# A change to a kernel

A Trainium2 kernel in raw Bass. Each change is traced through the code before it is run; then its result is given, and at the end why.

## The inputs

The reference program's inputs, by name, type and shape:

~~~text
x: float32 [16, 64, 64, 64]
L0_conv_wq: float32 [64, 64, 1, 1]
L0_conv_q_gamma: float32 [64]
L0_conv_q_beta: float32 [64]
L0_conv_q_mean: float32 [64]
L0_conv_q_var: float32 [64]
L0_conv_wk: float32 [64, 64, 3, 3]
L0_conv_k_gamma: float32 [64]
L0_conv_k_beta: float32 [64]
L0_conv_k_mean: float32 [64]
L0_conv_k_var: float32 [64]
L0_conv_wv: float32 [64, 64, 1, 1]
L0_conv_v_gamma: float32 [64]
L0_conv_v_beta: float32 [64]
L0_conv_v_mean: float32 [64]
L0_conv_v_var: float32 [64]
L0_conv_pos_h: float32 [64, 3, 1]
L0_conv_pos_w: float32 [64, 1, 3]
L0_conv_o_gamma: float32 [64]
L0_conv_o_beta: float32 [64]
L0_conv_o_mean: float32 [64]
L0_conv_o_var: float32 [64]
L1_conv_Wg: float32 [32, 64]
L1_conv_bg: float32 [32]
L1_conv_Wt: float32 [32, 64]
L1_conv_bt: float32 [32]
L1_conv_Wp: float32 [32, 64]
L1_conv_bp: float32 [32]
L1_conv_Ww: float32 [64, 32]
L1_conv_bw: float32 [64]
~~~

## The kernel

This version passes the check below. Parts that the changes do not touch are left out, as marked.

~~~python
from contextlib import ExitStack
import numpy as np
import concourse.bass as bass
from concourse import mybir
F32 = mybir.dt.float32
F16 = mybir.dt.float16
F32R = mybir.dt.float32r
ALU = mybir.AluOpType
ACT = mybir.ActivationFunctionType
AX_X = mybir.AxisListType.X
B, C, H, W = 16, 64, 64, 64
HW = H * W
K = 3
TAPS = K * K
HEADS = C // 8
CPH = C // HEADS
CI = 32
EPS = 1e-5
P = 128
PAIRS = B // 2
HP, WP = H + 2, W + 2
CH = 512
CHUNKS = HW // CH
CR = CH // W
QT = 1024
QUARTERS = HW // QT
QR = QT // W
GP = QT // 8
SPLIT = 4096.0
AV_RING = 9
MT = HW // P
STEPS = -(-MT // 3)
SUMS = STEPS - 1
ZRING = SUMS // 2
PRING = MT // 2
def layer0_attention(nc, x, consts, x1):
    with ExitStack() as ctx:
        def sb(name, shape, dt=F32):
            return ctx.enter_context(nc.sbuf_tensor(name, shape, dt))
        def sem(name):
            return ctx.enter_context(nc.semaphore(name))
# ... lines 42 to 59 left out
        spare = sb("spare", [P, 8])
# ... lines 61 to 75 left out
        ps = ctx.enter_context(nc.psum_tensor("psa", [P, 8, CH], F32))
        SPREAD, CONV = 2, 5
# ... lines 78 to 102 left out
        loads = [(wk, "wk"), (wq, "wq"), (wv, "wv"), (headsum, "headsum"), (sel_f, "sel"),
                 (bn, "bn"), (posh, "pos_h"), (posw, "pos_w")]
        block = ctx.enter_context(nc.Block())
        def steps(eng, step):
            with eng.Fori(0, PAIRS // 2 - 1) as d:
                for par in range(2):
                    with eng.Fori(0, QUARTERS) as u:
                        step(d * 2 + par, par, u, True)
            for par in range(2):
                with eng.Fori(0, QUARTERS) as u:
                    step(PAIRS - 2 + par, par, u, par == 0)
        @block.sync
        def _(sp):
            def load(hf, pair, c):
                for half, row in ((slice(0, C), 0), (slice(C, P), 1)):
                    sp.dma_start(xw[half, hf:hf + 1], x_pairs[:, bass.ds(pair, 1), :, bass.ds(c * CR + row, CR + 1), :])\
                        .then_inc(x_in[hf], 16)
            def load_next(n, pair, u, wrap):
                for hf in range(2):
                    sp.wait_ge(conv_done, 3 * (n + hf + 1))
                    if wrap:
                        load(hf, pair + 1, hf)
                    else:
                        load(hf, pair, 2 * u + 2 + hf)
            for dst, name in loads:
                sp.dma_start(dst[:], consts[name]).then_inc(const_in, 16)
            for hf in range(2):
                load(hf, 0, hf)
            with sp.Fori(0, QUARTERS - 1) as u:
                load_next(2 * u, 0, u, False)
            load_next(CHUNKS - 2, 0, 0, True)
            def step(pair, u, wrap, conv):
                g = pair * QUARTERS + u
                if conv:
                    load_next(CHUNKS + 2 * g, pair + 1, u, wrap)
                for hf in range(2):
                    sp.wait_ge(xo_ready, 2 + 2 * g + hf + 1)
                    sp.dma_start(x1_rows[:, bass.ds(pair, 1), bass.ds((u * 2 + hf) * CH, CH)],
                                 xo[:, hf:hf + 1, :]).then_inc(xo_free[hf], 16)
            with sp.Fori(0, PAIRS - 2) as pair:
                with sp.Fori(0, QUARTERS - 1) as u:
                    step(pair, u, False, True)
                step(pair, QUARTERS - 1, True, True)
            with sp.Fori(0, QUARTERS - 1) as u:
                step(PAIRS - 2, u, False, True)
            step(PAIRS - 2, QUARTERS - 1, False, False)
            with sp.Fori(0, QUARTERS) as u:
                step(PAIRS - 1, u, False, False)
            for hf in range(2):
                sp.wait_ge(xo_free[hf], 16 + 16 * B * CHUNKS // 4)
        @block.vector
        def _(dve):
            nc.vector.memset(kp[:], 0.0).then_inc(zeroed, 1)
            nc.vector.memset(vp[:], 0.0).then_inc(zeroed, 1)
            dve.wait_ge(const_in, 16 * len(loads))
            nc.vector.tensor_scalar(sel[:], sel_f[:], 1.0 / SPLIT, None, ALU.mult).then_inc(sel_ready, 1)
            nc.vector.tensor_scalar(veps[:], bn[:, 3, :], EPS, None, ALU.add).then_inc(bn_step, 1)
            dve.wait_ge(root_ready, 1)
            nc.vector.reciprocal(quot[:], root[:]).then_inc(bn_step, 1)
            dve.wait_ge(bn_step, 2)
            nc.vector.tensor_tensor(quot[:], quot[:], veps[:], ALU.mult).then_inc(bn_step, 1)
            dve.wait_ge(bn_step, 3)
            nc.vector.tensor_tensor(root2[:], quot[:], root[:], ALU.add).then_inc(bn_step, 1)
            dve.wait_ge(bn_step, 4)
            nc.vector.reciprocal(rinv[:], root2[:]).then_inc(bn_step, 1)
# ... lines 168 to 172 left out
            dve.wait_ge(bn_step, 7)
            nc.vector.tensor_tensor(shift[:], bn[:, 1, :], mi[:], ALU.subtract).then_inc(bn_step, 1)
            for i in range(K):
                nc.vector.tensor_scalar(pos[:, i, :], posw[:], posh[:, i:i + 1], None,
                                        ALU.add).then_inc(bn_step, 1)
            dve.wait_ge(bn_step, 8 + K)
            logits = ps[:, 0:3, :].rearrange("p a b -> p (a b)")[:, 0:TAPS * GP].rearrange(
                "p (t n) -> p t n", t=TAPS)
            halves = [slice(h * GP // 2, (h + 1) * GP // 2) for h in range(2)]
            def over_taps(a, h):
                return a[:, halves[h]].rearrange("p (o n) -> p o n", o=1).broadcast_to([P, TAPS, GP // 2])
            def step(pair, par, u, conv):
                g = pair * QUARTERS + u
                dve.wait_ge(conv_free, 3 + 3 * CHUNKS * (pair + 1))
                for t in range(TAPS):
                    dy, dx = t // K, t % K
                    dve.wait_ge(prod_free, TAPS * g + t + 1)
                    nc.vector.scalar_tensor_tensor(
# ... lines 191 to 193 left out
                        in1=q[:, par, bass.ds(u * QT, QT)].rearrange("p (a b) -> p a b", b=W),
                        op0=ALU.add, op1=ALU.mult).then_inc(prod_ready, 1)
                dve.wait_ge(prod_free, 3 + TAPS * (g + 1))
                for h in range(2):
                    nc.vector.tensor_reduce(lmax[:, halves[h]], logits[:, :, halves[h]].rearrange(
                        "p t n -> p n t"), AX_X, ALU.max).then_inc(max_ready, 1)
                for h in range(2):
                    dve.wait_ge(max_ready, 2 * g + h + 1)
                    nc.vector.tensor_tensor(lsub[:, :, halves[h]], logits[:, :, halves[h]],
                                            over_taps(lmax, h), ALU.subtract).then_inc(sub_ready, 1)
                for h in range(2):
                    dve.wait_ge(exp_ready, 2 * g + h + 1)
                    nc.vector.tensor_reduce(lsum[:, halves[h]], attn[:, :, halves[h]].rearrange(
                        "p t n -> p n t"), AX_X, ALU.add).then_inc(sum_ready, 1)
                for h in range(2):
                    dve.wait_ge(sum_ready, 2 * g + h + 1)
# ... lines 210 to 214 left out
                for h in range(2):
                    dve.wait_ge(hi_ready, 2 * g + h + 1)
                    nc.vector.scalar_tensor_tensor(out=attn_lo[:, :, halves[h]], in0=attn[:, :, halves[h]],
                                                   scalar=SPLIT, in1=attn_hi[:, :, halves[h]],
                                                   op0=ALU.mult, op1=ALU.subtract).then_inc(lo_ready, 1)
                for hf in range(2):
                    for t in range(TAPS):
# ... lines 222 to 231 left out
        @block.scalar
        def _(act):
            def evacuate(n, j, par, c):
                dst = [q[:, par, bass.ds(c * CH, CH)].rearrange("p (a b) -> p a b", b=W),
                       kp[:, par, bass.ds(c * CR + 1, CR), 1:W + 1],
                       vp[:, par, bass.ds(c * CR + 1, CR), 1:W + 1]][j]
                act.wait_ge(conv_done, 3 * n + j + 1)
                nc.scalar.activation(dst, ps[:, CONV + j, :].rearrange("p (a b) -> p a b", b=W),
                                     [ACT.Relu, ACT.Relu, ACT.Identity][j], bias=shift[:, j:j + 1],
                                     scale=inv[:, j:j + 1]).then_inc(conv_free, 1)
            act.wait_ge(bn_step, 1)
            nc.scalar.activation(root[:], veps[:], ACT.Sqrt).then_inc(root_ready, 1)
            act.wait_ge(bn_step, 8)
            act.wait_ge(zeroed, 2)
            nc.scalar.activation(root[:], mi[:], ACT.Exp).then_inc(root_ready, 1)
            with act.Fori(0, QUARTERS) as u:
                for hf in range(2):
                    for j in range(3):
                        evacuate(2 * u + hf, j, 0, 2 * u + hf)
            halves = [slice(h * GP // 2, (h + 1) * GP // 2) for h in range(2)]
            def step(pair, par, u, conv):
                g = pair * QUARTERS + u
                def next_pair(hf, js):
                    if conv:
                        for j in js:
                            evacuate(CHUNKS + 2 * g + hf, j, 1 - par, 2 * u + hf)
                act.wait_ge(av_ready, 3 + TAPS * CHUNKS * pair)
                next_pair(0, [0])
                for h in range(2):
                    act.wait_ge(sub_ready, 2 * g + h + 1)
                    nc.scalar.activation(attn[:, :, halves[h]], lsub[:, :, halves[h]],
                                         ACT.Exp).then_inc(exp_ready, 1)
                next_pair(0, [1, 2])
                for h in range(2):
                    act.wait_ge(attn_ready, 2 * g + h + 1)
                    nc.scalar.activation(attn_hi[:, :, halves[h]], attn[:, :, halves[h]], ACT.Copy,
                                         scale=SPLIT).then_inc(hi_ready, 1)
                next_pair(1, [0, 1, 2])
                for hf in range(2):
                    n = g * 2 + hf
                    act.wait_ge(av_free, AV_RING + TAPS * (n + 1))
                    act.wait_ge(xo_free[hf], 16 * (g + 1))
                    nc.scalar.activation(xo[:, hf, :], acc[:, hf, :], ACT.Relu, bias=shift[:, 3:4],
                                         scale=inv[:, 3:4]).then_inc(xo_ready, 1)
            steps(act, step)
        @block.gpsimd
        def _(pool):
            for i, (s, n) in enumerate([(conv_free, 3), (prod_free, 3), (av_ready, 3), (av_free, AV_RING),
                                        (xo_free[0], 16), (xo_free[1], 16), (xo_ready, 2)]):
                nc.gpsimd.memset(spare[:, i:i + 1], 0.0).then_inc(s, n)
            with pool.Fori(0, B * CHUNKS // 4) as g:
                for hf in range(2):
                    n = g * 2 + hf
                    for t in range(1, TAPS):
                        pool.wait_ge(av_ready, 3 + TAPS * n + t + 1)
                        if t == 1:
                            pool.wait_ge(xo_ready, n + 1)
                            first = av[:, (hf * TAPS) % AV_RING, :]
                        else:
                            pool.wait_ge(av_free, AV_RING + TAPS * n + t)
                            first = acc[:, hf, :]
                        nc.gpsimd.tensor_tensor(acc[:, hf, :], first, av[:, (hf * TAPS + t) % AV_RING, :],
                                                ALU.add).then_inc(av_free, 2 if t == 1 else 1)
        @block.tensor
        def _(pe):
            PIECES = [(0, 0)] + [(1, s) for s in range(2 * K)] + [(2, 0)]
            def pieces(m, hf, which):
                for piece in which:
                    j, s = PIECES[piece]
                    if piece == 0:
                        pe.wait_ge(x_in[hf], 32 * (m + 1))
                    if s == 0:
                        pe.wait_ge(conv_free, 3 * (2 * m + hf) + j + 1)
                    row, col = (s // K, s % K) if j == 1 else (1, 1)
                    w = [wq[:], wk[:, s, :], wv[:]][j]
                    last = j != 1 or s == 2 * K - 1
                    for i in range(2):
                        mm = nc.tensor.matmul(ps[C * i:C * i + C, CONV + j, :].rearrange("p (a b) -> p a b", b=W),
                                              w, xw[:, hf, i, row:row + CR, col:col + W],
                                              start=(s == 0), stop=last)
                    if last:
                        mm.then_inc(conv_done, 1)
            pe.wait_ge(const_in, 16 * len(loads))
            pe.wait_ge(sel_ready, 1)
            with pe.Fori(0, QUARTERS) as u:
                for hf in range(2):
                    pieces(u, hf, range(8))
            def step(pair, par, u, conv):
                g = pair * QUARTERS + u
                todo = [(hf, piece) for hf in range(2) for piece in range(8)] if conv else []
                def fill(n):
                    for _ in range(min(n, len(todo))):
                        hf, piece = todo.pop(0)
                        pieces(QUARTERS + g, hf, [piece])
                for t in range(TAPS):
                    pe.wait_ge(prod_ready, TAPS * g + t + 1)
                    for s in range(2):
                        for j in range(4):
                            mm = nc.tensor.matmul(
                                ps[32 * j:32 * j + 32, t // 4, (t % 4) * GP:(t % 4 + 1) * GP],
                                headsum[:, s, :], prod[:, t % 3, (2 * j + s) * GP:(2 * j + s + 1) * GP],
                                start=(s == 0), stop=(s == 1))
                    mm.then_inc(prod_free, 1)
                    if t in (0, 1, 3, 4, 6, 7):
                        fill(1)
                fill(8)
                pe.wait_ge(lo_ready, 2 * (g + 1))
                for hf in range(2):
                    for t in range(TAPS):
                        a = (g * 2 + hf) * TAPS + t
                        pe.wait_ge(av_ready, a + 1)
                        for i in range(4):
                            out = ps[:, SPREAD + t % 3, i * GP:(i + 1) * GP]
                            grp = 4 * hf + i
                            nc.tensor.matmul(out, sel[:, grp, :], attn_hi[:, t, :], start=True, stop=False)
                            mm = nc.tensor.matmul(out, sel[:, grp, :], attn_lo[:, t, :], start=False, stop=True)
                        mm.then_inc(spread_done, 1)
                        if hf == 0 and t in (2, 6):
                            fill(1)
            steps(pe, step)
def layer1_attention(nc, x1, consts, out):
    with ExitStack() as ctx:
        def sb(name, shape, dt=F32):
            return ctx.enter_context(nc.sbuf_tensor(name, shape, dt))
        def sem(name):
            return ctx.enter_context(nc.semaphore(name))
        KR = 3 * CI
        w_theta = sb("w_theta", [P, 2, P])
        w_phi = sb("w_phi", [P, 2, P])
        w_out = sb("w_out", [P, 2, P])
        ident = sb("ident", [P, P])
        bias = sb("bias", [P, 2])
        bw = sb("bw", [P, 1])
        spare = sb("spare1", [P, 9])
        xb = sb("xb", [P, 2, HW])
        th = sb("th", [P, 2, HW], F32R)
        ph = sb("ph", [P, 2, HW], F32R)
        th_stage = sb("th_stage", [P, CH], F32R)
        gs = sb("gs", [P, HW])
        gt = sb("gt", [P, 2, MT, CI])
        ones = sb("ones", [P, CI])
        prob = sb("prob", [P, PRING, CH])
        psum3 = sb("psum3", [P, ZRING, CH])
        tmax = sb("tmax", [P, 4, CHUNKS])
        nmax = sb("nmax", [P, 4])
        ysb = sb("ysb", [P, CH])
        rz = sb("rz", [P, CH])
        yn = sb("yn", [P, CH])
        osb = sb("osb", [P, CH])
        ps = ctx.enter_context(nc.psum_tensor("psb", [P, 8, CH], F32))
        YB, MISC = 6, 7
        const_in = sem("const1_in")
        set_up = sem("set_up")
        ones_set = sem("ones_set")
        xb_in = [sem("xb_in0"), sem("xb_in1")]
        theta_mm = sem("theta_mm")
        phi_mm = sem("phi_mm")
        theta_hi = sem("theta_hi")
        phi_hi = sem("phi_hi")
        theta_lo = sem("theta_lo")
        phi_lo = sem("phi_lo")
        gt_ready = sem("gt_ready")
        staged = sem("staged")
        max_mm = sem("max_mm")
        max_free = sem("max_free")
        nmax_ready = sem("nmax_ready")
        row_mm = sem("row_mm")
        row_ready = sem("row_ready")
        score_mm = sem("score_mm")
        exp_done = sem("exp_done")
# ... lines 402 to 405 left out
        out_mm = sem("out_mm")
        rz_ready = sem("rz_ready")
        yn_ready = sem("yn_ready")
        o_ready = sem("o_ready")
        o_stored = sem("o_stored")
        xb_rows = x1.rearrange("(p i) c n -> (i c) p n", i=2)
        loads = [(w_theta, "w_theta"), (w_phi, "w_phi"), (w_out, "w_out"), (ident, "ident"),
                 (bias, "bias"), (bw, "bw")]
        QUADS = B // 4
        block = ctx.enter_context(nc.Block())
        MAX_SLOTS = [3] * (STEPS - 3) + [4, 4, 0]
        SLOT0 = [sum(MAX_SLOTS[:s]) for s in range(STEPS)]
        assert sum(MAX_SLOTS) == 32
        def images(eng, body, peeled=1):
            with eng.Fori(0, QUADS) as quad:
                for j in range(4):
                    b = quad * 4 + j
                    body(j, 0, b, quad)
                    with eng.Fori(1, CHUNKS - peeled) as c:
                        body(j, c, b, quad)
                    for c in range(CHUNKS - peeled, CHUNKS):
                        body(j, c, b, quad)
        def is_last(c):
            return isinstance(c, int) and c == CHUNKS - 1
        def is_first(c):
            return isinstance(c, int) and c == 0
        @block.sync
        def _(sp):
            for dst, name in loads:
                sp.dma_start(dst[:], consts[name]).then_inc(const_in, 16)
            def load(slot, pair):
                sp.dma_start(xb[:, slot:slot + 1, :], xb_rows[:, bass.ds(pair, 1), :]).then_inc(xb_in[slot], 16)
            def quad_stores(quad, last):
                for j in range(4):
                    with sp.Fori(0, CHUNKS) as c:
                        b = quad * 4 + j
                        r = C * (j % 2)
                        sp.wait_ge(o_ready, b * CHUNKS + c + 1)
                        sp.dma_start(out[bass.ds(b, 1), :, bass.ds(c * CH, CH)].rearrange("b c n -> c b n"),
                                     osb[r:r + C, :].rearrange("p (o n) -> p o n", o=1)).then_inc(o_stored, 16)
                    if j == 1:
                        load(0, 0 if last else quad * 2 + 2)
                    if j == 3 and not last:
                        load(1, quad * 2 + 3)
            load(0, 0)
            load(1, 1)
            with sp.Fori(0, QUADS - 1) as quad:
                quad_stores(quad, False)
            quad_stores(QUADS - 1, True)
            sp.wait_ge(o_stored, 16 + 16 * B * CHUNKS)
            sp.wait_ge(xb_in[0], 16 * (QUADS + 1))
        @block.gpsimd
        def _(pool):
            nc.gpsimd.memset(ones[:], 0.0).then_inc(ones_set, 1)
            pool.wait_ge(ones_set, 1)
            nc.gpsimd.memset(ones[:, 0:1], 1.0).then_inc(ones_set, 1)
            pool.wait_ge(ones_set, 2)
            nc.gpsimd.memset(ph[KR:KR + 1, 1, :].bitcast(F32), 1.0).then_inc(set_up, 1)
            pool.wait_ge(set_up, 2)
            nc.gpsimd.memset(spare[:, 0:1], 0.0).then_inc(max_free, 4)
            nc.gpsimd.memset(spare[:, 1:2], 0.0).then_inc(exp_done, 2)
            nc.gpsimd.memset(spare[:, 2:3], 0.0).then_inc(pv_done, STEPS)
            nc.gpsimd.memset(spare[:, 8:9], 0.0).then_inc(z_ready, SUMS)
            nc.gpsimd.memset(spare[:, 3:4], 0.0).then_inc(phi_lo, 2)
            nc.gpsimd.memset(spare[:, 4:5], 0.0).then_inc(y_ready, 1)
            nc.gpsimd.memset(spare[:, 5:6], 0.0).then_inc(yn_ready, 1)
            nc.gpsimd.memset(spare[:, 6:7], 0.0).then_inc(out_mm, 1)
            nc.gpsimd.memset(spare[:, 7:8], 0.0).then_inc(o_stored, 16)
            def step(g, t):
                n = t // 3
                dst = psum3[:, n % ZRING, :]
                if n >= ZRING:
                    pool.wait_ge(pv_done, STEPS + STEPS * g + (n - ZRING + 1) + 1)
                else:
                    pool.wait_ge(pv_done, STEPS * g + (n + SUMS - ZRING + 1) + 1)
                pool.wait_ge(exp_done, 2 + MT * g + t + 2)
                nc.gpsimd.tensor_tensor(dst, prob[:, t % PRING, :], prob[:, (t + 1) % PRING, :],
                                        ALU.add).then_inc(pair_added, 1)
                pool.wait_ge(exp_done, 2 + MT * g + t + 3)
                pool.wait_ge(pair_added, SUMS * g + n + 1)
                nc.gpsimd.tensor_tensor(dst, dst, prob[:, (t + 2) % PRING, :], ALU.add).then_inc(z_ready, 1)
            with pool.Fori(0, B * CHUNKS) as g:
                for n in range(SUMS):
                    step(g, 3 * n)
        def pe_theta(n, j, c, bank=MISC):
            return nc.tensor.matmul(ps[0:KR, bank, :], w_theta[:, j % 2, 0:KR],
                                    xb[:, (j // 2) % 2, bass.ds(c * CH, CH)],
                                    start=True, stop=True).then_inc(theta_mm, 1)
        def pe_phi(n, j, c, bank=MISC):
            return nc.tensor.matmul(ps[:, bank, :], w_phi[:, j % 2, :],
                                    xb[:, (j // 2) % 2, bass.ds(c * CH, CH)],
                                    start=True, stop=True).then_inc(phi_mm, 1)
        @block.tensor
        def _(pe):
            def max_slot(k, m, buf, projected=None):
                if k == 0:
                    pe.wait_ge(staged, m + 1)
                if projected is not None and k == 28:
                    pe.wait_ge(phi_lo, projected)
                pe.wait_ge(max_free, 32 * m + k + 1)
                nc.tensor.matmul(ps[:, 2 + k % 4, :], th_stage[0:KR, (k % 4) * P:(k % 4 + 1) * P],
                                 ph[0:KR, buf, (k // 4) * CH:(k // 4 + 1) * CH],
                                 start=True, stop=True).then_inc(max_mm, 1)
            def max_row(m):
                pe.wait_ge(nmax_ready, m + 1)
                for i in range(4):
                    mm = nc.tensor.matmul(ps[KR:KR + 1, MISC, i * P:(i + 1) * P], nmax[:, i:i + 1],
                                          ident[:], start=True, stop=True)
                mm.then_inc(row_mm, 1)
            pe.wait_ge(const_in, 16 * len(loads))
            pe.wait_ge(xb_in[0], 16)
            pe.wait_ge(set_up, 2)
            with pe.Fori(0, CHUNKS // 2) as cc:
                for par in range(2):
                    c = 2 * cc + par
                    pe.wait_ge(phi_lo, 1 + c)
                    pe_theta(c, 0, c, 2 * par)
                    pe_phi(c, 0, c, 2 * par + 1)
            pe.wait_ge(phi_lo, 2 + CHUNKS)
            pe.wait_ge(phi_hi, 2 * CHUNKS)
            for k in range(32):
                max_slot(k, 0, 0)
            max_row(0)
            def body(j, c, b, quad):
                g = b * CHUNKS + c
                cur, nxt = j % 2, (j + 1) % 2
                jn = (j + 1) % 4
                mbuf = nxt if is_last(c) else cur
                projected = 2 + CHUNKS * (b + 2) if is_last(c) else None
                def weighted_sum(s):
                    tiles = range(3 * s, min(3 * s + 3, MT))
                    pe.wait_ge(exp_done, 2 + MT * g + tiles[-1] + 1)
                    if s == 0:
                        pe.wait_ge(gt_ready, b + 1)
                        pe.wait_ge(y_ready, 1 + g)
                    for t in tiles:
                        mm = nc.tensor.matmul(ps[CI * (t % 3):CI * (t % 3) + CI, YB, :], gt[:, cur, t, :],
                                              prob[:, t % PRING, :], start=(t < 3), stop=(t >= MT - 3))
                    zs = []
                    if s >= 1:
                        pe.wait_ge(z_ready, SUMS + SUMS * g + s)
                        zs.append(psum3[:, (s - 1) % ZRING, :])
                    if s == STEPS - 1:
                        zs += [prob[:, t % PRING, :] for t in tiles]
                    for i, z in enumerate(zs):
                        mm = nc.tensor.matmul(ps[KR:P, YB, :], ones[:], z, start=(s == 1),
                                              stop=(s == STEPS - 1 and i == len(zs) - 1))
                    mm.then_inc(pv_done, 1)
                def output(done):
                    pe.wait_ge(row_ready, done + 1)
                    pe.wait_ge(y_ready, 1 + done)
                    nc.tensor.matmul(ps[:, MISC, :], w_out[:, cur, :], ysb[:], start=True,
                                     stop=True).then_inc(out_mm, 1)
                pe.wait_ge(row_ready, g + 1)
                for s in range(STEPS):
                    slots = [SLOT0[s] + i for i in range(MAX_SLOTS[s])]
                    for t in range(3 * s, min(3 * s + 3, MT)):
                        if slots:
                            max_slot(slots.pop(0), g + 1, mbuf, projected)
                        pe.wait_ge(exp_done, MT * g + t + 1)
                        nc.tensor.matmul(ps[:, t % 2, :], ph[0:KR + 1, cur, t * P:(t + 1) * P],
                                         th[0:KR + 1, cur, bass.ds(c * CH, CH)], start=True,
                                         stop=True).then_inc(score_mm, 1)
                    if s == 1 and not is_first(c):
                        output(g)
                    if s == 5:
                        pe.wait_ge(yn_ready, 1 + g)
                        if jn == 2:
                            pe.wait_ge(xb_in[1], 16 * (quad + 1))
                        if jn == 0:
                            pe.wait_ge(xb_in[0], 16 * (quad + 2))
                        pe_theta(g, jn, c)
                    if s == 7:
                        pe.wait_ge(theta_lo, CHUNKS + g + 1)
                        pe_phi(g, jn, c)
                    if s >= 1:
                        weighted_sum(s - 1)
                    for k in slots:
                        max_slot(k, g + 1, mbuf, projected)
                    if s == STEPS - 1:
                        pe.wait_ge(phi_hi, 2 * (CHUNKS + g + 1))
                        pe.wait_ge(phi_lo, 2 + CHUNKS + g + 1)
                        max_row(g + 1)
                weighted_sum(STEPS - 1)
                if is_last(c):
                    output(g + 1)
            images(pe, body)
        @block.scalar
        def _(act):
            def theta_upper(n, buf, c, bank=MISC):
                act.wait_ge(theta_mm, n + 1)
                nc.scalar.activation(th[0:KR, buf, bass.ds(c * CH, CH)], ps[0:KR, bank, :], ACT.Identity,
                                     bias=bias[0:KR, 0:1]).then_inc(theta_hi, 1)
            def phi_upper(n, buf, c, b, bank=MISC):
                act.wait_ge(phi_mm, n + 1)
                nc.scalar.activation(ph[0:KR, buf, bass.ds(c * CH, CH)], ps[0:KR, bank, :], ACT.Identity,
                                     bias=bias[0:KR, 1:2]).then_inc(phi_hi, 1)
                if b is not None:
                    act.wait_ge(gt_ready, b + 1)
                nc.scalar.activation(gs[KR:P, bass.ds(c * CH, CH)], ps[KR:P, bank, :], ACT.Identity,
                                     bias=bias[KR:P, 1:2]).then_inc(phi_hi, 1)
            def row_of_maxima(m, buf, c):
                act.wait_ge(row_mm, m + 1)
                nc.scalar.activation(th[KR:KR + 1, buf, bass.ds(c * CH, CH)], ps[KR:KR + 1, MISC, :],
                                     ACT.Copy).then_inc(row_ready, 1)
            act.wait_ge(const_in, 16 * len(loads))
            with act.Fori(0, CHUNKS // 2) as cc:
                for par in range(2):
                    c = 2 * cc + par
                    theta_upper(c, 0, c, 2 * par)
                    phi_upper(c, 0, c, None, 2 * par + 1)
            row_of_maxima(0, 0, 0)
            def body(j, c, b, quad):
                g = b * CHUNKS + c
                cur, nxt = j % 2, (j + 1) % 2
                for t in range(MT):
                    if t >= PRING:
                        act.wait_ge(pv_done, STEPS + STEPS * g + (t - PRING) // 3 + 1)
                        act.wait_ge(z_ready, SUMS + SUMS * g + (t - PRING) // 3 + 1)
                    else:
                        act.wait_ge(pv_done, STEPS * g + (t + PRING) // 3 + 1)
                        act.wait_ge(z_ready, SUMS * g + min((t + PRING) // 3 + 1, SUMS))
                    act.wait_ge(score_mm, MT * g + t + 1)
                    nc.scalar.activation(prob[:, t % PRING, :], ps[:, t % 2, :], ACT.Exp).then_inc(exp_done, 1)
                    if t == 18:
                        theta_upper(CHUNKS + g, nxt, c)
                    if t == 24:
                        phi_upper(CHUNKS + g, nxt, c, b)
                if is_last(c):
                    row_of_maxima(g + 1, nxt, 0)
                else:
                    row_of_maxima(g + 1, cur, c + 1)
                act.wait_ge(pv_done, STEPS + STEPS * (g + 1))
                act.wait_ge(out_mm, 1 + g)
                nc.scalar.copy(ysb[:], ps[:, YB, :]).then_inc(y_ready, 1)
            images(act, body)
        @block.vector
        def _(dve):
            def theta_lower(n, buf, c, bank=MISC):
                part = th[2 * CI:KR, buf, bass.ds(c * CH, CH)]
                dve.wait_ge(theta_hi, n + 1)
                nc.vector.scalar_tensor_tensor(out=part, in0=ps[2 * CI:KR, bank, :], scalar=bias[2 * CI:KR, 0:1],
                                               in1=part.bitcast(F32), op0=ALU.add,
                                               op1=ALU.subtract).then_inc(theta_lo, 1)
            def phi_lower(n, buf, c, bank=MISC):
                part = ph[CI:2 * CI, buf, bass.ds(c * CH, CH)]
                dve.wait_ge(phi_hi, 2 * (n + 1))
                nc.vector.scalar_tensor_tensor(out=part, in0=ps[CI:2 * CI, bank, :], scalar=bias[CI:2 * CI, 1:2],
                                               in1=part.bitcast(F32), op0=ALU.add,
                                               op1=ALU.subtract).then_inc(phi_lo, 1)
            def transpose_g(b, buf):
                dve.wait_ge(phi_hi, 2 * CHUNKS * (b + 1))
                for k in range(4):
                    src = gs[KR:P, :].rearrange("p (t k i) -> p t k i", k=4, i=CI)[:, :, k, :]
                    ins = nc.vector.transpose(gt[CI * k:CI * k + CI, buf, :, 0:CI], src)
                ins.then_inc(gt_ready, 1)
            def stage(have, buf, c):
                dve.wait_ge(theta_lo, have)
                nc.vector.tensor_scalar(th_stage[0:KR, :], th[0:KR, buf, bass.ds(c * CH, CH)].bitcast(F32),
                                        1.0, None, ALU.mult).then_inc(staged, 1)
            def reduce_slot(k, m):
                dve.wait_ge(max_mm, 32 * m + k + 1)
                nc.vector.tensor_reduce(tmax[:, k % 4, k // 4:k // 4 + 1], ps[:, 2 + k % 4, :], AX_X,
                                        ALU.max).then_inc(max_free, 1)
            def negated_maxima(m, first=False):
                dve.wait_ge(max_free, 4 + 32 * (m + 1))
                if not first:
                    dve.wait_ge(row_mm, m)
                nc.vector.tensor_reduce(nmax[:], tmax[:], AX_X, ALU.max, negate=True).then_inc(nmax_ready, 1)
            nc.vector.memset(ph[KR:KR + 1, 0, :].bitcast(F32), 1.0).then_inc(set_up, 1)
            dve.wait_ge(const_in, 16 * len(loads))
            dve.wait_ge(set_up, 2)
            with dve.Fori(0, CHUNKS // 2) as cc:
                for par in range(2):
                    c = 2 * cc + par
                    theta_lower(c, 0, c, 2 * par)
                    phi_lower(c, 0, c, 2 * par + 1)
            transpose_g(0, 0)
            stage(1, 0, 0)
            for k in range(32):
                reduce_slot(k, 0)
            negated_maxima(0, first=True)
            stage(2, 0, 1)
            def body(j, c, b, quad):
                g = b * CHUNKS + c
                nxt = (j + 1) % 2
                r = C * (j % 2)
                z = C - r
                def reciprocals(done, part):
                    dve.wait_ge(out_mm, 1 + done)
                    cols = slice(part * P, (part + 1) * P)
                    nc.vector.reciprocal(rz[r:r + C, cols], ps[z:z + C, MISC, cols]).then_inc(rz_ready, 1)
                def normalized(done):
                    dve.wait_ge(rz_ready, 4 * done)
                    nc.vector.tensor_tensor(yn[r:r + C, :], ps[r:r + C, MISC, :], rz[r:r + C, :],
                                            ALU.mult).then_inc(yn_ready, 1)
                def finished(done, oc):
                    dve.wait_ge(yn_ready, 1 + done)
                    dve.wait_ge(o_stored, 16 * done)
                    nc.vector.scalar_tensor_tensor(out=osb[r:r + C, :], in0=yn[r:r + C, :],
                                                   scalar=bw[r:r + C, :],
                                                   in1=xb[r:r + C, j // 2, bass.ds(oc * CH, CH)],
                                                   op0=ALU.add, op1=ALU.add).then_inc(o_ready, 1)
                for s in range(STEPS):
                    for k in range(SLOT0[s], SLOT0[s] + MAX_SLOTS[s]):
                        reduce_slot(k, g + 1)
                    if not is_first(c):
                        if s in (2, 3):
                            reciprocals(g, 2 * s - 4)
                            reciprocals(g, 2 * s - 3)
                        if s == 3:
                            normalized(g)
                        if s == 4:
                            finished(g, c - 1)
                    if s == 6:
                        theta_lower(CHUNKS + g, nxt, c)
                    if s == 8:
                        phi_lower(CHUNKS + g, nxt, c)
                negated_maxima(g + 1)
                if isinstance(c, int) and c >= CHUNKS - 2:
                    stage(CHUNKS * (b + 1) + (c + 2) % CHUNKS + 1, nxt, (c + 2) % CHUNKS)
                else:
                    stage(CHUNKS * (b + 1), j % 2, c + 2)
                if is_last(c):
                    transpose_g(b + 1, nxt)
                    for part in range(4):
                        reciprocals(g + 1, part)
                    normalized(g + 1)
                    finished(g + 1, c)
            images(dve, body, peeled=2)
def conv_attention_kernel(nc, x, consts, out):
    x1 = nc.dram_tensor("x1_scratch", [B, C, HW], F32, kind="Internal").ap()
    layer0_attention(nc, x, consts, x1)
    layer1_attention(nc, x1, consts, out)
def lay_out(a):
# ... lines 741 to 755 left out
    z["pos_w"] = np.concatenate([a["L0_conv_pos_w"][:, 0, :]] * 2)
    z["headsum"] = np.zeros((P, 2, 32), f)
    z["sel"] = np.zeros((P, 8, P), f)
    for ch in range(P):
        head = ch // CPH
        for s in range(2):
            z["headsum"][ch, s, 16 * s + head] = 1
        for grp in range(8):
            z["sel"][16 * grp + head, grp, ch] = 1
    z["w_theta"] = np.zeros((P, 2, P), f)
    z["w_phi"] = np.zeros((P, 2, P), f)
    z["w_out"] = np.zeros((P, 2, P), f)
    for i in range(2):
        rows = slice(C * i, C * i + C)
        for r in range(3):
            z["w_theta"][rows, i, CI * r:CI * r + CI] = a["L1_conv_Wt"].T
            z["w_phi"][rows, i, CI * r:CI * r + CI] = a["L1_conv_Wp"].T
        z["w_phi"][rows, i, 3 * CI:] = a["L1_conv_Wg"].T
        for h in range(3):
            z["w_out"][CI * h:CI * h + CI, i, rows] = a["L1_conv_Ww"].T
        z["w_out"][3 * CI, i, C - C * i:2 * C - C * i] = 1
    z["ident"] = np.eye(P, dtype=f)
    none = np.zeros(CI, f)
    z["bias"] = np.stack([np.concatenate([a["L1_conv_bt"]] * 3 + [none]),
                          np.concatenate([a["L1_conv_bp"]] * 3 + [a["L1_conv_bg"]])], axis=1)
    z["bw"] = np.concatenate([a["L1_conv_bw"]] * 2)[:, None]
    return z
def kernel(**inputs):
# ... lines 784 to 791 left out
    aps = {name: nc.dram_tensor(f"in_{name}", v.shape, mybir.dt.from_np(v.dtype), kind="ExternalInput").ap()
           for name, v in arrays.items()}
    out = nc.dram_tensor("out_0_dram", (B, C, HW), F32, kind="ExternalOutput").ap()
# ... lines 795 to 798 left out
~~~

## The check

Each version is built for the chip and then run in the instruction-level simulator with its race detector on. The run must end, and the outputs must be finite and agree with the reference within bounds. A version can fail by a data race, a semaphore race, a deadlock, NaN or inf, wrong values, a read of memory that it has not written, or a refusal by the build. The simulator fills memory that was never written with NaN and refuses most reads of bytes that still belong to an earlier tile.

## Change 1, to the kernel above

~~~diff
--- before.py
+++ after.py
@@ -356,13 +356,12 @@
         def sem(name):
             return ctx.enter_context(nc.semaphore(name))
         KR = 3 * CI
-        w_theta = sb("w_theta", [P, 2, P])
-        w_phi = sb("w_phi", [P, 2, P])
+        w_proj = sb("w_proj", [P, 2, P])
         w_out = sb("w_out", [P, 2, P])
         ident = sb("ident", [P, P])
         bias = sb("bias", [P, 2])
         bw = sb("bw", [P, 1])
-        spare = sb("spare1", [P, 9])
+        spare = sb("spare1", [P, 10])
         xb = sb("xb", [P, 2, HW])
         th = sb("th", [P, 2, HW], F32R)
         ph = sb("ph", [P, 2, HW], F32R)
@@ -384,12 +383,12 @@
         set_up = sem("set_up")
         ones_set = sem("ones_set")
         xb_in = [sem("xb_in0"), sem("xb_in1")]
-        theta_mm = sem("theta_mm")
-        phi_mm = sem("phi_mm")
+        proj_mm = sem("proj_mm")
         theta_hi = sem("theta_hi")
         phi_hi = sem("phi_hi")
         theta_lo = sem("theta_lo")
         phi_lo = sem("phi_lo")
+        g_out = sem("g_out")
         gt_ready = sem("gt_ready")
         staged = sem("staged")
         max_mm = sem("max_mm")
@@ -409,7 +408,7 @@
         o_ready = sem("o_ready")
         o_stored = sem("o_stored")
         xb_rows = x1.rearrange("(p i) c n -> (i c) p n", i=2)
-        loads = [(w_theta, "w_theta"), (w_phi, "w_phi"), (w_out, "w_out"), (ident, "ident"),
+        loads = [(w_proj, "w_proj"), (w_out, "w_out"), (ident, "ident"),
                  (bias, "bias"), (bw, "bw")]
         QUADS = B // 4
         block = ctx.enter_context(nc.Block())
@@ -466,7 +465,8 @@
             nc.gpsimd.memset(spare[:, 1:2], 0.0).then_inc(exp_done, 2)
             nc.gpsimd.memset(spare[:, 2:3], 0.0).then_inc(pv_done, STEPS)
             nc.gpsimd.memset(spare[:, 8:9], 0.0).then_inc(z_ready, SUMS)
-            nc.gpsimd.memset(spare[:, 3:4], 0.0).then_inc(phi_lo, 2)
+            nc.gpsimd.memset(spare[:, 3:4], 0.0).then_inc(phi_lo, 4)
+            nc.gpsimd.memset(spare[:, 9:10], 0.0).then_inc(g_out, 4)
             nc.gpsimd.memset(spare[:, 4:5], 0.0).then_inc(y_ready, 1)
             nc.gpsimd.memset(spare[:, 5:6], 0.0).then_inc(yn_ready, 1)
             nc.gpsimd.memset(spare[:, 6:7], 0.0).then_inc(out_mm, 1)
@@ -487,14 +487,9 @@
             with pool.Fori(0, B * CHUNKS) as g:
                 for n in range(SUMS):
                     step(g, 3 * n)
-        def pe_theta(n, j, c, bank=MISC):
-            return nc.tensor.matmul(ps[0:KR, bank, :], w_theta[:, j % 2, 0:KR],
-                                    xb[:, (j // 2) % 2, bass.ds(c * CH, CH)],
-                                    start=True, stop=True).then_inc(theta_mm, 1)
-        def pe_phi(n, j, c, bank=MISC):
-            return nc.tensor.matmul(ps[:, bank, :], w_phi[:, j % 2, :],
-                                    xb[:, (j // 2) % 2, bass.ds(c * CH, CH)],
-                                    start=True, stop=True).then_inc(phi_mm, 1)
+        def pe_project(j, c, bank=MISC):
+            nc.tensor.matmul(ps[:, bank, :], w_proj[:, j % 2, :], xb[:, (j // 2) % 2, bass.ds(c * CH, CH)],
+                             start=True, stop=True).then_inc(proj_mm, 1)
         @block.tensor
         def _(pe):
             def max_slot(k, m, buf, projected=None):
@@ -515,14 +510,14 @@
             pe.wait_ge(const_in, 16 * len(loads))
             pe.wait_ge(xb_in[0], 16)
             pe.wait_ge(set_up, 2)
-            with pe.Fori(0, CHUNKS // 2) as cc:
-                for par in range(2):
-                    c = 2 * cc + par
+            with pe.Fori(0, CHUNKS // 4) as cc:
+                for par in range(4):
+                    c = 4 * cc + par
                     pe.wait_ge(phi_lo, 1 + c)
-                    pe_theta(c, 0, c, 2 * par)
-                    pe_phi(c, 0, c, 2 * par + 1)
-            pe.wait_ge(phi_lo, 2 + CHUNKS)
-            pe.wait_ge(phi_hi, 2 * CHUNKS)
+                    pe.wait_ge(g_out, 1 + c)
+                    pe_project(0, c, par)
+            pe.wait_ge(phi_lo, 4 + CHUNKS)
+            pe.wait_ge(g_out, 4 + CHUNKS)
             for k in range(32):
                 max_slot(k, 0, 0)
             max_row(0)
@@ -531,7 +526,7 @@
                 cur, nxt = j % 2, (j + 1) % 2
                 jn = (j + 1) % 4
                 mbuf = nxt if is_last(c) else cur
-                projected = 2 + CHUNKS * (b + 2) if is_last(c) else None
+                projected = 4 + CHUNKS * (b + 2) if is_last(c) else None
                 def weighted_sum(s):
                     tiles = range(3 * s, min(3 * s + 3, MT))
                     pe.wait_ge(exp_done, 2 + MT * g + tiles[-1] + 1)
@@ -556,35 +551,35 @@
                     pe.wait_ge(y_ready, 1 + done)
                     nc.tensor.matmul(ps[:, MISC, :], w_out[:, cur, :], ysb[:], start=True,
                                      stop=True).then_inc(out_mm, 1)
-                pe.wait_ge(row_ready, g + 1)
                 for s in range(STEPS):
                     slots = [SLOT0[s] + i for i in range(MAX_SLOTS[s])]
+                    if s == 0:
+                        max_slot(slots.pop(0), g + 1, mbuf, projected)
+                        max_slot(slots.pop(0), g + 1, mbuf, projected)
+                        pe.wait_ge(row_ready, g + 1)
                     for t in range(3 * s, min(3 * s + 3, MT)):
-                        if slots:
-                            max_slot(slots.pop(0), g + 1, mbuf, projected)
+                        if t % 3 == 2:
+                            for k in slots:
+                                max_slot(k, g + 1, mbuf, projected)
+                            slots = []
                         pe.wait_ge(exp_done, MT * g + t + 1)
                         nc.tensor.matmul(ps[:, t % 2, :], ph[0:KR + 1, cur, t * P:(t + 1) * P],
                                          th[0:KR + 1, cur, bass.ds(c * CH, CH)], start=True,
                                          stop=True).then_inc(score_mm, 1)
                     if s == 1 and not is_first(c):
                         output(g)
-                    if s == 5:
+                    if s == 6:
                         pe.wait_ge(yn_ready, 1 + g)
                         if jn == 2:
                             pe.wait_ge(xb_in[1], 16 * (quad + 1))
                         if jn == 0:
                             pe.wait_ge(xb_in[0], 16 * (quad + 2))
-                        pe_theta(g, jn, c)
-                    if s == 7:
-                        pe.wait_ge(theta_lo, CHUNKS + g + 1)
-                        pe_phi(g, jn, c)
+                        pe_project(jn, c)
                     if s >= 1:
                         weighted_sum(s - 1)
-                    for k in slots:
-                        max_slot(k, g + 1, mbuf, projected)
                     if s == STEPS - 1:
-                        pe.wait_ge(phi_hi, 2 * (CHUNKS + g + 1))
-                        pe.wait_ge(phi_lo, 2 + CHUNKS + g + 1)
+                        pe.wait_ge(g_out, 4 + CHUNKS + g + 1)
+                        pe.wait_ge(phi_lo, 4 + CHUNKS + g + 1)
                         max_row(g + 1)
                 weighted_sum(STEPS - 1)
                 if is_last(c):
@@ -593,27 +588,29 @@
         @block.scalar
         def _(act):
             def theta_upper(n, buf, c, bank=MISC):
-                act.wait_ge(theta_mm, n + 1)
-                nc.scalar.activation(th[0:KR, buf, bass.ds(c * CH, CH)], ps[0:KR, bank, :], ACT.Identity,
-                                     bias=bias[0:KR, 0:1]).then_inc(theta_hi, 1)
-            def phi_upper(n, buf, c, b, bank=MISC):
-                act.wait_ge(phi_mm, n + 1)
-                nc.scalar.activation(ph[0:KR, buf, bass.ds(c * CH, CH)], ps[0:KR, bank, :], ACT.Identity,
-                                     bias=bias[0:KR, 1:2]).then_inc(phi_hi, 1)
+                act.wait_ge(proj_mm, n + 1)
+                nc.scalar.activation(th[0:2 * CI, buf, bass.ds(c * CH, CH)], ps[0:2 * CI, bank, :],
+                                     ACT.Identity, bias=bias[0:2 * CI, 0:1]).then_inc(theta_hi, 1)
+            def phi_upper(rows, buf, c, bank=MISC):
+                nc.scalar.activation(ph[rows, buf, bass.ds(c * CH, CH)], ps[2 * CI:KR, bank, :],
+                                     ACT.Identity, bias=bias[2 * CI:KR, 1:2]).then_inc(phi_hi, 1)
+            def g_whole(c, b, bank=MISC):
                 if b is not None:
                     act.wait_ge(gt_ready, b + 1)
                 nc.scalar.activation(gs[KR:P, bass.ds(c * CH, CH)], ps[KR:P, bank, :], ACT.Identity,
-                                     bias=bias[KR:P, 1:2]).then_inc(phi_hi, 1)
+                                     bias=bias[KR:P, 1:2]).then_inc(g_out, 1)
             def row_of_maxima(m, buf, c):
                 act.wait_ge(row_mm, m + 1)
                 nc.scalar.activation(th[KR:KR + 1, buf, bass.ds(c * CH, CH)], ps[KR:KR + 1, MISC, :],
                                      ACT.Copy).then_inc(row_ready, 1)
             act.wait_ge(const_in, 16 * len(loads))
-            with act.Fori(0, CHUNKS // 2) as cc:
-                for par in range(2):
-                    c = 2 * cc + par
-                    theta_upper(c, 0, c, 2 * par)
-                    phi_upper(c, 0, c, None, 2 * par + 1)
+            with act.Fori(0, CHUNKS // 4) as cc:
+                for par in range(4):
+                    c = 4 * cc + par
+                    theta_upper(c, 0, c, par)
+                    phi_upper(slice(2 * CI, KR), 0, c, par)
+                    phi_upper(slice(CI, 2 * CI), 0, c, par)
+                    g_whole(c, None, par)
             row_of_maxima(0, 0, 0)
             def body(j, c, b, quad):
                 g = b * CHUNKS + c
@@ -627,10 +624,14 @@
                         act.wait_ge(z_ready, SUMS * g + min((t + PRING) // 3 + 1, SUMS))
                     act.wait_ge(score_mm, MT * g + t + 1)
                     nc.scalar.activation(prob[:, t % PRING, :], ps[:, t % 2, :], ACT.Exp).then_inc(exp_done, 1)
-                    if t == 18:
+                    if t == 20:
                         theta_upper(CHUNKS + g, nxt, c)
+                    if t == 21:
+                        phi_upper(slice(2 * CI, KR), nxt, c)
+                    if t == 23:
+                        phi_upper(slice(CI, 2 * CI), nxt, c)
                     if t == 24:
-                        phi_upper(CHUNKS + g, nxt, c, b)
+                        g_whole(c, b)
                 if is_last(c):
                     row_of_maxima(g + 1, nxt, 0)
                 else:
@@ -642,19 +643,20 @@
         @block.vector
         def _(dve):
             def theta_lower(n, buf, c, bank=MISC):
-                part = th[2 * CI:KR, buf, bass.ds(c * CH, CH)]
+                at = bass.ds(c * CH, CH)
                 dve.wait_ge(theta_hi, n + 1)
-                nc.vector.scalar_tensor_tensor(out=part, in0=ps[2 * CI:KR, bank, :], scalar=bias[2 * CI:KR, 0:1],
-                                               in1=part.bitcast(F32), op0=ALU.add,
-                                               op1=ALU.subtract).then_inc(theta_lo, 1)
+                nc.vector.scalar_tensor_tensor(out=th[2 * CI:KR, buf, at], in0=ps[0:CI, bank, :],
+                                               scalar=bias[0:CI, 0:1], in1=th[0:CI, buf, at].bitcast(F32),
+                                               op0=ALU.add, op1=ALU.subtract).then_inc(theta_lo, 1)
             def phi_lower(n, buf, c, bank=MISC):
-                part = ph[CI:2 * CI, buf, bass.ds(c * CH, CH)]
+                at = bass.ds(c * CH, CH)
                 dve.wait_ge(phi_hi, 2 * (n + 1))
-                nc.vector.scalar_tensor_tensor(out=part, in0=ps[CI:2 * CI, bank, :], scalar=bias[CI:2 * CI, 1:2],
-                                               in1=part.bitcast(F32), op0=ALU.add,
-                                               op1=ALU.subtract).then_inc(phi_lo, 1)
+                nc.vector.scalar_tensor_tensor(out=ph[0:CI, buf, at], in0=ps[2 * CI:KR, bank, :],
+                                               scalar=bias[2 * CI:KR, 1:2],
+                                               in1=ph[2 * CI:KR, buf, at].bitcast(F32),
+                                               op0=ALU.add, op1=ALU.subtract).then_inc(phi_lo, 1)
             def transpose_g(b, buf):
-                dve.wait_ge(phi_hi, 2 * CHUNKS * (b + 1))
+                dve.wait_ge(g_out, 4 + CHUNKS * (b + 1))
                 for k in range(4):
                     src = gs[KR:P, :].rearrange("p (t k i) -> p t k i", k=4, i=CI)[:, :, k, :]
                     ins = nc.vector.transpose(gt[CI * k:CI * k + CI, buf, :, 0:CI], src)
@@ -675,11 +677,11 @@
             nc.vector.memset(ph[KR:KR + 1, 0, :].bitcast(F32), 1.0).then_inc(set_up, 1)
             dve.wait_ge(const_in, 16 * len(loads))
             dve.wait_ge(set_up, 2)
-            with dve.Fori(0, CHUNKS // 2) as cc:
-                for par in range(2):
-                    c = 2 * cc + par
-                    theta_lower(c, 0, c, 2 * par)
-                    phi_lower(c, 0, c, 2 * par + 1)
+            with dve.Fori(0, CHUNKS // 4) as cc:
+                for par in range(4):
+                    c = 4 * cc + par
+                    theta_lower(c, 0, c, par)
+                    phi_lower(c, 0, c, par)
             transpose_g(0, 0)
             stage(1, 0, 0)
             for k in range(32):
@@ -707,6 +709,10 @@
                                                    in1=xb[r:r + C, j // 2, bass.ds(oc * CH, CH)],
                                                    op0=ALU.add, op1=ALU.add).then_inc(o_ready, 1)
                 for s in range(STEPS):
+                    if s == 7:
+                        theta_lower(CHUNKS + g, nxt, c)
+                    if s == 8:
+                        phi_lower(CHUNKS + g, nxt, c)
                     for k in range(SLOT0[s], SLOT0[s] + MAX_SLOTS[s]):
                         reduce_slot(k, g + 1)
                     if not is_first(c):
@@ -717,10 +723,6 @@
                             normalized(g)
                         if s == 4:
                             finished(g, c - 1)
-                    if s == 6:
-                        theta_lower(CHUNKS + g, nxt, c)
-                    if s == 8:
-                        phi_lower(CHUNKS + g, nxt, c)
                 negated_maxima(g + 1)
                 if isinstance(c, int) and c >= CHUNKS - 2:
                     stage(CHUNKS * (b + 1) + (c + 2) % CHUNKS + 1, nxt, (c + 2) % CHUNKS)
@@ -762,15 +764,11 @@
             z["headsum"][ch, s, 16 * s + head] = 1
         for grp in range(8):
             z["sel"][16 * grp + head, grp, ch] = 1
-    z["w_theta"] = np.zeros((P, 2, P), f)
-    z["w_phi"] = np.zeros((P, 2, P), f)
+    z["w_proj"] = np.zeros((P, 2, P), f)
     z["w_out"] = np.zeros((P, 2, P), f)
     for i in range(2):
         rows = slice(C * i, C * i + C)
-        for r in range(3):
-            z["w_theta"][rows, i, CI * r:CI * r + CI] = a["L1_conv_Wt"].T
-            z["w_phi"][rows, i, CI * r:CI * r + CI] = a["L1_conv_Wp"].T
-        z["w_phi"][rows, i, 3 * CI:] = a["L1_conv_Wg"].T
+        z["w_proj"][rows, i] = np.concatenate([a[f"L1_conv_W{n}"].T for n in "ttpg"], axis=1)
         for h in range(3):
             z["w_out"][CI * h:CI * h + CI, i, rows] = a["L1_conv_Ww"].T
         z["w_out"][3 * CI, i, C - C * i:2 * C - C * i] = 1
~~~

### Trace

1. Hunks in order.
 - `w_theta`, `w_phi` become one `w_proj`; `spare` grows to 10 columns.
 - `theta_mm`, `phi_mm` become `proj_mm`; `g_out` is new.
 - `loads` shrinks from 6 entries to 5.
 - Pool preloads `phi_lo` with 4 (was 2) and `g_out` with 4, through `spare[:, 9:10]`.
 - `pe_project` writes one bank, all 128 partitions.
 - The PE prologue uses banks 0 to 3, one per chunk.
 - `projected` uses 4; the PE body moves `row_ready` and the max slots, and projects at s == 6.
 - ACT: `theta_upper` writes `th[0:64]`; `phi_upper` runs twice from PSUM 64:96; `g_whole` is new; they run at t = 20, 21, 23, 24.
 - DVE: both lowers change rows and move to the heads of s = 7 and 8; `transpose_g` waits on `g_out`.
 - `lay_out` builds `w_proj`.

2. Do the algebra and the rows agree? `"ttpg"` puts theta in PSUM rows 0:32 and 32:64, phi in 64:96, g in 96:128. `th` becomes hi, hi, lo. `ph` becomes lo (0:32), hi (32:64), hi (64:96). The products are hi·lo + hi·hi + lo·hi, the same three as before. Biases: `bias[0:64, 0]` is bt, `bias[64:96, 1]` is bp, `bias[96:128, 1]` is bg. Row 96 of `th` and `ph` keeps its own writers. The values agree.

3. Are the operands legal? `theta_lower` reads PSUM 0:32, `th[0:CI]` and scalar `bias[0:CI]`; its two SBUF inputs both start at partition 0. `phi_lower` reads PSUM 64:96, `ph[2 * CI:KR]` and `bias[2 * CI:KR]`, both SBUF inputs at 64. The Trainium skill's Vector page restricts the start quadrants of SBUF inputs and allows one PSUM tensor input; an output in another quadrant is not forbidden there. The second `phi_upper` reads 64:96 and writes 32:64, one whole quadrant to another. `w_proj` is loaded by name from `consts`, and every engine using constants waits `16 * len(loads)`, now 80. Nothing is unwritten.

4. Prologue banks. Chunk c waits `phi_lo` and `g_out` at 1 + c. For c = 0 to 3 the preload of 4 suffices. For c = 4, 5 means the preload plus chunk 0's `phi_lower` and `g_whole`, so bank 0 is free; c = 7 needs 8, meaning chunk 3 is done. `theta_lower` precedes `phi_lower` on DVE and both uppers precede `g_whole` on ACT, which the skill calls strict FIFO. Could an engine's increment stand in for Pool's? Chunk 0 must be projected before ACT or DVE can increment, and it needs Pool's 4 first. After the loop, `4 + CHUNKS` = 12 on both semaphores covers all eight chunks before `max_slot` reuses banks 2 and 3.

5. Can ACT and DVE meet in one bank? `theta_lower` waits `theta_hi`, then reads quadrant 0 while ACT may be reading 64:96 or 96:128 of that same bank. `phi_lower` waits `phi_hi` at `2 * (n + 1)`, so both reads of 64:96 are complete; `g_whole` may overlap it, but in quadrant 3. The skill's PSUM page says collisions are per bank × 32-partition quadrant, and that different quadrants of one bank ran clean. Each quadrant has ordered readers: theta's by `theta_hi`, phi's by `phi_hi`, g's by ACT alone. This overlap is new and is the point to remember.

6. MISC in the body. Before `pe_project`, PE has `row_ready` at g + 1 and `yn_ready` at 1 + g, so the maxima row and the normalizer reads are finished. After it, the next MISC writer is `max_row(g + 1)`, behind `g_out` at 4 + CHUNKS + g + 1 and `phi_lo` at the same value. At g = 0 that is 13: preload 4, eight prologue chunks, this one. `phi_lo` covers the earlier `theta_lower`, so removing PE's `theta_lo` wait leaves nothing uncovered. `output` still waits `row_ready` before overwriting the row.

7. Do the uppers in the body lack a wait? `phi_upper` and `g_whole` have none on `proj_mm`, but `theta_upper` waits `CHUNKS + g + 1` earlier on the same queue, and the one matmul produced all rows. Old readers of `th[nxt]` and `ph[nxt]` are PE matmuls issued before the projection, and the skill says matmuls complete in program order.

8. Can the new order deadlock? SLOT0 is 0, 3, ..., 24, 28, 32.
 - Start of g: slots 0 and 1 need `staged` g + 2. Staging for m = 1 is in the prologue; later ones follow `negated_maxima` of the previous body and need no progress from PE in the new body.
 - s = 6: slots 18 to 20 need reduction 16. Score 20 needs exp 18. The projection follows score 20, and ACT only then blocks at t = 20 in `theta_upper`. `yn_ready` comes from DVE s = 3, or from the prior body's tail when c = 0.
 - s = 7: DVE blocks on `theta_hi`, which follows that projection. PE slots 21 to 23 need reduction 19, done at DVE s = 6.
 - s = 8: `phi_lower` needs the copy after exp 23. Score 23 follows slots 21 to 23, already possible. Slots 24 to 27 need reduction 23, from DVE s = 7.
 - s = 9, c = 7: slot 28 waits `phi_lo` at 4 + CHUNKS(b + 2), reached by `phi_lower` at s = 8. Slot 31 needs reduction 27, after it.
 - s = 10 has no slots, so none is dropped for lack of a `t % 3 == 2` tile.
 No cycle appears.

9. Do early max slots read finished data? They read `th_stage`, covered by `staged`, and `ph`. At c = 7, m = g + 1 uses `ph[nxt]`: chunks 0 to 6 were closed by earlier bodies' s = 10 waits and chunk 7 by slot 28's wait. Moving `row_ready` below slots 0 and 1 matters only to row 96, which those slots exclude with `0:KR`; it still precedes score 0.

10. `gs` and the transpose. `g_whole` in image b waits `gt_ready` b + 1, so the old `gs` has been transposed. `transpose_g(0)` waits `g_out` 12, all eight chunks; `transpose_g(b + 1)` waits 4 + 8(b + 2), including this body's t = 24 copy. `phi_hi` still gains exactly 2 per chunk, matching `phi_lower`.

11. Weighing. Parts of `lay_out` and `kernel` are left out, but the printed `w_proj` lines fill every column. No fault was found. The riskiest new access is `theta_lower` reading bank MISC while ACT reads its phi rows; `in0=ps[0:CI, bank, :]` against `ps[2 * CI:KR, bank, :]` closes it by quadrant, with `dve.wait_ge(theta_hi, n + 1)` for the shared rows. The forecast is a pass, with a small remaining chance of a bank conflict if the detector is coarser than a quadrant.

Verdict before the run: it passes the check (chance of passing: 84 in 100).

### Result

The version passed the check.

## Why change 1 passed

A near version deadlocked:

~~~text
DeadlockException: Deadlock detected!
simulate(): machine quiescent with 7 timeline(s) still parked — deadlock:
  Core 0: PE waits for DVE, DVE waits for PE.
  The program has branches, so an instruction said to be still to come may never run.
  Core 0: PE is stuck at I-5585 (RegisterAlu, just before kernel.py:506): phi_lo (Sem135) is 17 and must be >= 18. DVE I-12820 (TensorScalarPtr, kernel.py:656) adds 1 on each pass of its loop, and DVE is stuck in that loop at I-13349; 15 more instructions would add to it.
[cut]
~~~

From that version to this one (the hunks that bear on the fault; 13 others are left out):

~~~diff
--- before.py
+++ after.py
@@ -532,5 +527,5 @@
                 jn = (j + 1) % 4
                 mbuf = nxt if is_last(c) else cur
-                projected = 2 + CHUNKS * (b + 2) if is_last(c) else None
+                projected = 4 + CHUNKS * (b + 2) if is_last(c) else None
                 def weighted_sum(s):
                     tiles = range(3 * s, min(3 * s + 3, MT))
@@ -711,4 +710,8 @@
                                                    op0=ALU.add, op1=ALU.add).then_inc(o_ready, 1)
                 for s in range(STEPS):
+                    if s == 7:
+                        theta_lower(CHUNKS + g, nxt, c)
+                    if s == 8:
+                        phi_lower(CHUNKS + g, nxt, c)
                     for k in range(SLOT0[s], SLOT0[s] + MAX_SLOTS[s]):
                         reduce_slot(k, g + 1)
@@ -721,8 +724,4 @@
                         if s == 4:
                             finished(g, c - 1)
-                    if s == 7:
-                        theta_lower(CHUNKS + g, nxt, c)
-                    if s == 9:
-                        phi_lower(CHUNKS + g, nxt, c)
                 negated_maxima(g + 1)
                 if isinstance(c, int) and c >= CHUNKS - 2:
~~~

The easiest place to break is the order of `phi_lower` and the reductions on the Vector queue in the last chunk. There `max_slot` has PE wait at k == 28 for `phi_lo` to reach `projected`. `SLOT0` gives step 8 slots 24 to 27 and step 9 slots 28 to 31. This version calls `phi_lower` under `if s == 8:` ahead of the `reduce_slot` loop, so the increment precedes `reduce_slot(28, ...)`. Its own input, two `phi_hi` increments at t = 21 and 23, needs no slot above 23.

The near version ran the loop first and called `phi_lower` under `if s == 9:`. DVE then had to reduce slots 28 to 31 first, while PE would not issue slot 28 before that increment. Its message fits: `phi_lo` "is 17 and must be >= 18". Its preload line is not printed; taken as 2, as its `projected` line implies, 17 is 2 + 8 from the prologue + 7 from chunks 0 to 6 of image 0, and 18 is `2 + CHUNKS * (b + 2)` at b = 0. The DVE instruction at I-13349 is likely the wait of `reduce_slot(28, ...)`; the message does not name it.

The deciding rule comes from the code: the DVE program waits in its written order. The message confirms the cycle. The new bank sharing in MISC stays in different quadrants, which the PSUM skill page calls clean. The simulator pass settles nothing about the chip.

The trace in hindsight. The forecast was right. Step 8 decided it: "slot 28 waits `phi_lo`", reached by `phi_lower` at s = 8.

Step 3 names the wrong page for "allows one PSUM tensor input": that limit is stated on the PSUM page, not the Vector page. The limit itself holds, and both lowers keep to it.

Step 7 is false in "Old readers of `th[nxt]` and `ph[nxt]` are PE matmuls": DVE's `stage` and `theta_lower` also read `th`, and `phi_lower` reads `ph`. PE's earlier `staged` and `phi_lo` waits order those reads before the projection.

Step 8 is false in "from the prior body's tail when c = 0": at g = 0 there is no prior body, and the Pool preload of 1 meets `yn_ready`.

The result settles the open doubt of step 11 for the simulator: its detector raised no bank conflict. Step 11 noted that `lay_out` and `kernel` are partly left out.

To carry over. When a producer such as `phi_lower` moves within a Vector queue, check that it comes before the first wait on that queue whose own supplier, here PE's slot 28, waits for that producer's semaphore.
